# Cross-attention block with residual, then a GELU feed-forward with residual

A Trainium2 kernel in raw Bass, and a series of changes to it. Each change is traced through the code, then its result is given.

A first block loads the weights, folds the value and output projections into one matrix per head and splits most weights into a rounded part and its remainder. The second block walks over pairs of sequences, 128 tokens at a time, four pairs per loop round. The PE makes scores, folded values, transposes and projections. The scalar and vector engines empty its PSUM banks and share the softmax with the GpSimd engine, and the sync engine loads the inputs. A third block runs the feed-forward on tiles of 512 tokens with two buffers of each kind. Each engine runs its own program, and counting semaphores give the order between engines: a wait names how many increments must have come.

## The inputs

The reference program's inputs, by name, type and shape:

~~~text
x: float32 [128, 64, 128]
ctx_1024: float32 [128, 64, 128]
L0_xattn_Wq: float32 [128, 1024]
L0_xattn_Wk: float32 [128, 1024]
L0_xattn_Wv: float32 [128, 1024]
L0_xattn_Wo: float32 [1024, 128]
L0_xattn_bo: float32 [128]
L0_xattn_W1: float32 [128, 512]
L0_xattn_b1: float32 [512]
L0_xattn_W2: float32 [512, 128]
L0_xattn_b2: float32 [128]
~~~

## The kernel

This version passes the check below.

~~~python
from contextlib import ExitStack
import concourse.bass as bass
from concourse import mybir
FP32 = mybir.dt.float32
FP32R = mybir.dt.float32r
ALU = mybir.AluOpType
ACT = mybir.ActivationFunctionType
AX = mybir.AxisListType
def cross_attention_block(nc, x, context, wq, wk, wv, wo, bo, w1, b1, w2, b2, out):
    sequences, length, dim = x.shape
    inner = wq.shape[1]
    ff = w1.shape[1]
    d_head = 64
    P = 128
    HP = inner // P
    FC = ff // P
    tokens = sequences * length
    PAIRS = tokens // P
    GROUPS = PAIRS // 2
    GT = 2 * P
    HALF = HP // 2
    BANK = 512
    SCALE = float(d_head) ** -0.5
    ROUNDS = PAIRS // 4
    FT = 4 * P
    FSTEPS = tokens // FT
    x_rows = x.rearrange("b l d -> (b l) d").rearrange("(t p) d -> p t d", p=P)
    c_rows = context.rearrange("b l d -> (b l) d").rearrange("(t p) d -> p t d", p=P)
    out_rows = out.rearrange("b l d -> (b l) d").rearrange("(t p) d -> p t d", p=P)
    with ExitStack() as outer:
        def sb(name, shape, dt=FP32, to=outer):
            return to.enter_context(nc.sbuf_tensor(name, shape, dt))
        def sem(name, to=outer):
            return to.enter_context(nc.semaphore(name))
        bank = [outer.enter_context(nc.psum_tensor(f"bank{n}", [P, BANK], FP32)) for n in range(8)]
        ident = sb("ident", [P, P])
        wq_hi, wq_lo = sb("wq_hi", [P, inner], FP32R), sb("wq_lo", [P, inner], FP32R)
        wk_hi, wk_lo = sb("wk_hi", [P, inner], FP32R), sb("wk_lo", [P, inner], FP32R)
        vo_hi, vo_lo = sb("vo_hi", [P, 2, HP, dim], FP32R), sb("vo_lo", [P, 2, HP, dim], FP32R)
        w1_hi, w1_lo = sb("w1_hi", [P, ff], FP32R), sb("w1_lo", [P, ff], FP32R)
        w2_hi, w2_lo = sb("w2_hi", [P, FC, dim], FP32R), sb("w2_lo", [P, FC, dim], FP32R)
        bo_all = sb("bo_all", [P, 2, dim])
        b1_col, b2_col = sb("b1_col", [P, FC]), sb("b2_col", [P, 1])
        x1 = sb("x1", [P, PAIRS, dim])
        with ExitStack() as ctx:
            wq_f, wk_f, wv_f = (sb(n, [P, inner], to=ctx) for n in ("wq_f", "wk_f", "wv_f"))
            wo_f, wvT = sb("wo_f", [P, HP, dim], to=ctx), sb("wvT", [P, HP, dim], to=ctx)
            w1_f, w2_f = sb("w1_f", [P, ff], to=ctx), sb("w2_f", [P, FC, dim], to=ctx)
            loaded = [sem(f"loaded{n}", ctx) for n in range(4)]
            zeroed, ident_ready = sem("zeroed", ctx), sem("ident_ready", ctx)
            turned, wvT_ready, vo_ready = sem("turned", ctx), sem("wvT_ready", ctx), sem("vo_ready", ctx)
            rounded, split = sem("rounded", ctx), sem("split", ctx)
            with nc.Block() as block:
                @block.sync
                def _(sp):
                    sp.dma_start(wv_f[:, :], wv).then_inc(loaded[0], 16)
                    sp.dma_start(wo_f[:, :, :], wo.rearrange("(h p) n -> p h n", p=P)).then_inc(loaded[0], 16)
                    sp.dma_start(wq_f[:, :], wq).then_inc(loaded[1], 16)
                    sp.dma_start(wk_f[:, :], wk).then_inc(loaded[1], 16)
                    sp.dma_start(w1_f[:, :], w1).then_inc(loaded[2], 16)
                    sp.dma_start(w2_f[:, :, :], w2.rearrange("(c p) n -> p c n", p=P)).then_inc(loaded[2], 16)
                    for n in range(2):
                        sp.dma_start(bo_all[:, n, :], bo.partition_broadcast(P)).then_inc(loaded[3], 16)
                    with nc.allow_non_contiguous_dma(reason="512 biases, once"):
                        sp.dma_start(b1_col[:, :], b1.rearrange("(c p) -> p c", p=P)).then_inc(loaded[3], 16)
                        sp.dma_start(b2_col[:, :], b2.rearrange("(p o) -> p o", o=1)).then_inc(loaded[3], 16)
                    sp.wait_ge(loaded[3], 64)
                @block.gpsimd
                def _(pool):
                    nc.gpsimd.memset(ident[:, :], 0.0).then_inc(zeroed, 1)
                    pool.wait_ge(zeroed, 1)
                    nc.gpsimd.affine_select(out=ident[:, :], in_=ident[:, :], compare_op=ALU.not_equal,
                                            fill=1.0, base=0, pattern=[[-1, P]],
                                            channel_multiplier=1).then_inc(ident_ready, 1)
                @block.tensor
                def _(pe):
                    pe.wait_ge(loaded[0], 32)
                    pe.wait_ge(ident_ready, 1)
                    for h in range(HP):
                        last = nc.tensor.transpose(bank[h // 4][:, (h % 4) * P:(h % 4 + 1) * P],
                                                   wv_f[:, h * P:(h + 1) * P], ident[:, :])
                    last.then_inc(turned, 1)
                    pe.wait_ge(wvT_ready, 1)
                    for h in range(HP):
                        for odd in range(2):
                            r = slice(odd * d_head, (odd + 1) * d_head)
                            last = nc.tensor.matmul(bank[2 + 2 * odd + h // 4][:, (h % 4) * P:(h % 4 + 1) * P],
                                                    wvT[r, h, :], wo_f[r, h, :], start=True, stop=True)
                    last.then_inc(vo_ready, 1)
                @block.scalar
                def _(act):
                    act.wait_ge(turned, 1)
                    for n in range(2):
                        last = nc.scalar.activation(wvT[:, 4 * n:4 * n + 4, :], bank[n][:, :].rearrange(
                            "p (h n) -> p h n", h=4), ACT.Copy)
                    last.then_inc(wvT_ready, 1)
                    act.wait_ge(loaded[1], 32)
                    nc.scalar.activation(wq_hi[:, :], wq_f[:, :], ACT.Copy).then_inc(rounded, 1)
                    nc.scalar.activation(wk_hi[:, :], wk_f[:, :], ACT.Copy).then_inc(rounded, 1)
                    act.wait_ge(loaded[2], 32)
                    nc.scalar.activation(w1_hi[:, :], w1_f[:, :], ACT.Copy).then_inc(rounded, 1)
                    nc.scalar.activation(w2_hi[:, :, :], w2_f[:, :, :], ACT.Copy).then_inc(rounded, 1)
                    act.wait_ge(vo_ready, 1)
                    for n in range(4):
                        nc.scalar.activation(vo_hi[:, n // 2, 4 * (n % 2):4 * (n % 2) + 4, :],
                                             bank[2 + n][:, :].rearrange("p (h n) -> p h n", h=4),
                                             ACT.Copy).then_inc(rounded, 1)
                @block.vector
                def _(dve):
                    dve.wait_ge(loaded[1], 32)
                    dve.wait_ge(loaded[2], 32)
                    dve.wait_ge(rounded, 4)
                    nc.vector.tensor_tensor(wq_lo[:, :], wq_f[:, :], wq_hi[:, :].bitcast(FP32), ALU.subtract)
                    nc.vector.tensor_tensor(wk_lo[:, :], wk_f[:, :], wk_hi[:, :].bitcast(FP32), ALU.subtract)
                    nc.vector.tensor_tensor(w1_lo[:, :], w1_f[:, :], w1_hi[:, :].bitcast(FP32), ALU.subtract)
                    nc.vector.tensor_tensor(w2_lo[:, :, :], w2_f[:, :, :], w2_hi[:, :, :].bitcast(FP32),
                                            ALU.subtract)
                    for n in range(4):
                        hs = slice(4 * (n % 2), 4 * (n % 2) + 4)
                        dve.wait_ge(rounded, 5 + n)
                        last = nc.vector.tensor_tensor(
                            vo_lo[:, n // 2, hs, :], bank[2 + n][:, :].rearrange("p (h n) -> p h n", h=4),
                            vo_hi[:, n // 2, hs, :].bitcast(FP32), ALU.subtract)
                    last.then_inc(split, 1)
                    dve.wait_ge(split, 1)
        with ExitStack() as ctx:
            xt_in = [sb(f"x_in{n}", [P, 2, dim], to=ctx) for n in range(2)]
            ct_in = [sb(f"c_in{n}", [P, 2, dim], to=ctx) for n in range(2)]
            xT_hi = [sb(f"xT_hi{n}", [P, GT], FP32R, ctx) for n in range(2)]
            xT_lo = [sb(f"xT_lo{n}", [P, GT], FP32R, ctx) for n in range(2)]
            cT_hi = [sb(f"cT_hi{n}", [P, 2, 3 * length], FP32R, ctx) for n in range(2)]
            cT_lo = [sb(f"cT_lo{n}", [P, 2, 3 * length], FP32R, ctx) for n in range(2)]
            qT = [sb(f"qT{n}", [P, HP, GT], to=ctx) for n in range(2)]
            kT = [sb(f"kT{n}", [P, HP, 2, 4, length], to=ctx) for n in range(2)]
            cvo = [sb(f"cvo{n}", [P, 2, HP, dim], to=ctx) for n in range(2)]
            probs = [sb(f"probs{n}", [P, 2 * HP, length], to=ctx) for n in range(2)]
            probsT = [sb(f"probsT{n}", [P, HP, P], to=ctx) for n in range(2)]
            top = [sb(f"top{n}", [P, 2 * HP], to=ctx) for n in range(2)]
            total = [sb(f"total{n}", [P, 2 * HP], to=ctx) for n in range(2)]
            inverse = [sb(f"inverse{n}", [P, 2 * HP], to=ctx) for n in range(2)]
            score_bank, proj_bank, turn_bank, out_bank = bank[0:2], bank[2:6], bank[6], bank[7]
            arrived = [sem(f"arrived{n}", ctx) for n in range(2)]
            kT_zeroed = sem("kT_zeroed", ctx)
            inputs_turned = sem("inputs_turned", ctx)
            hi_ready = sem("hi_ready", ctx)
            lo_ready = sem("lo_ready", ctx)
            bias_added = sem("bias_added", ctx)
            proj_ready = sem("proj_ready", ctx)
            proj_act = sem("proj_act", ctx)
            proj_dve = sem("proj_dve", ctx)
            scores_ready = sem("scores_ready", ctx)
            top_ready = sem("top_ready", ctx)
            shifted = sem("shifted", ctx)
            exp_ready = sem("exp_ready", ctx)
            total_ready = sem("total_ready", ctx)
            inverse_ready = sem("inverse_ready", ctx)
            probs_ready = sem("probs_ready", ctx)
            probs_turned = sem("probs_turned", ctx)
            probsT_act = sem("probsT_act", ctx)
            probsT_dve = sem("probsT_dve", ctx)
            out_ready = sem("out_ready", ctx)
            out_added = sem("out_added", ctx)
            def without_qk(p):
                return 4 if isinstance(p, int) and p == PAIRS - 1 else 0
            def proj_made(p, n):
                return 8 * p + 8 + n + 1 - without_qk(p)
            def taken_by_act(p, n):
                return 6 * p + 8 + (n + 1 if n < 2 else n - 1) - without_qk(p)
            def taken_by_dve(p, n):
                return 2 * p + (n - 1)
            with nc.Block() as block:
                @block.sync
                def _(sp):
                    for g in range(2):
                        sp.dma_start(xt_in[g][:, :, :], x_rows[:, 2 * g:2 * g + 2, :]).then_inc(arrived[g], 16)
                        sp.dma_start(ct_in[g][:, :, :], c_rows[:, 2 * g:2 * g + 2, :]).then_inc(arrived[g], 16)
                    with sp.Fori(1, ROUNDS) as i:
                        for n in range(2):
                            sp.wait_ge(inputs_turned, 2 * i + n - 1)
                            sp.wait_ge(bias_added, 2 * i + n - 1)
                            at = i * 4 + 2 * n
                            sp.dma_start(xt_in[n][:, :, :], x_rows[:, bass.ds(at, 2), :]).then_inc(arrived[n], 16)
                            sp.dma_start(ct_in[n][:, :, :], c_rows[:, bass.ds(at, 2), :]).then_inc(arrived[n], 16)
                @block.gpsimd
                def _(pool):
                    def add_bias(i, n):
                        pool.wait_ge(arrived[n], 32 * i + 32)
                        nc.gpsimd.tensor_tensor(x1[:, bass.ds(i * 4 + 2 * n, 2), :], xt_in[n][:, :, :],
                                                bo_all[:, :, :], ALU.add).then_inc(bias_added, 1)
                    def normalise(i, j):
                        p = 4 * i + j
                        for h in range(2):
                            s = slice(h * HP, (h + 1) * HP)
                            v = probs[j % 2][:, s, :]
                            pool.wait_ge(exp_ready, 2 * p + h + 1)
                            pool.wait_ge(inverse_ready, 2 * p + h + 1)
                            nc.gpsimd.tensor_tensor(
                                v, v, inverse[j % 2][:, s].unsqueeze(2).broadcast_to([P, HP, length]),
                                ALU.mult).then_inc(probs_ready, 1)
                    for n in range(2):
                        nc.gpsimd.memset(kT[n][:, :, :, :, :], 0.0).then_inc(kT_zeroed, 1)
                    for n in range(2):
                        add_bias(0, n)
                    with pool.Fori(0, ROUNDS - 1) as i:
                        for j in range(4):
                            normalise(i, j)
                            if j % 2:
                                add_bias(i + 1, j // 2)
                    for j in range(4):
                        normalise(ROUNDS - 1, j)
                @block.tensor
                def _(pe):
                    def turn_inputs(i, n, p):
                        pe.wait_ge(arrived[n], 32 * i + 32)
                        if not isinstance(p, int) or p >= 0:
                            pe.wait_ge(probsT_dve, p)
                        else:
                            pe.wait_ge(lo_ready, 2 * i + n)
                        for s, t in enumerate((xt_in[n][:, 0, :], xt_in[n][:, 1, :],
                                               ct_in[n][:, 0, :], ct_in[n][:, 1, :])):
                            last = nc.tensor.transpose(turn_bank[:, s * P:(s + 1) * P], t, ident[:, :])
                        last.then_inc(inputs_turned, 1)
                    def make_qk(p, group, n, which, bank_no):
                        hi, lo = (wq_hi, wq_lo) if which == 0 else (wk_hi, wk_lo)
                        if which == 0:
                            in_hi, in_lo = xT_hi[n][:, :], xT_lo[n][:, :]
                        else:
                            in_hi, in_lo = cT_hi[n][:, :, 0:P], cT_lo[n][:, :, 0:P]
                        to = proj_bank[bank_no]
                        for h in range(2):
                            cols = slice((2 * bank_no + h) * P, (2 * bank_no + h + 1) * P)
                            o = to[:, h * GT:(h + 1) * GT]
                            o = o if which == 0 else o.rearrange("p (t n) -> p t n", t=2)
                            nc.tensor.matmul(o, hi[:, cols], in_hi, start=True, stop=False)
                            nc.tensor.matmul(o, hi[:, cols], in_lo, start=False, stop=False)
                            last = nc.tensor.matmul(o, lo[:, cols], in_hi, start=False, stop=True)
                        last.then_inc(proj_ready, 1)
                    def scores(i, j):
                        p, g = 4 * i + j, j // 2
                        for h in range(HP):
                            if h % HALF == 0 and (not isinstance(p, int) or p > 0):
                                pe.wait_ge(shifted, 2 * p - 1 + h // HALF)
                            if j % 2 == 0 and h % 2 == 0:
                                pe.wait_ge(proj_act, taken_by_act(p - 1, 4 + h // 2)
                                           if not isinstance(p, int) or p > 0 else 4 + h // 2 + 1)
                            for b in range(2):
                                at = (j % 2) * P + b * length
                                last = nc.tensor.matmul(
                                    score_bank[h // HALF][b * length:(b + 1) * length,
                                                          (h % HALF) * P:(h % HALF + 1) * P],
                                    qT[g][:, h, at:at + length],
                                    kT[g][:, h, j % 2, 2 * b:2 * b + 2, :].rearrange("p s k -> p (s k)"),
                                    start=True, stop=True)
                            if h % HALF == HALF - 1:
                                last.then_inc(scores_ready, 1)
                    def make_cvo(i, j):
                        p, g = 4 * i + j, j // 2
                        pe.wait_ge(hi_ready, 2 * i + g + 1)
                        pe.wait_ge(lo_ready, 2 * i + g + 1)
                        for n in range(4):
                            odd, hs = n // 2, slice(4 * (n % 2), 4 * (n % 2) + 4)
                            if not without_qk(p):
                                pe.wait_ge(proj_act, taken_by_act(p - 1, 4 + n))
                            elif n < 2:
                                pe.wait_ge(proj_act, taken_by_act(p - 1, n))
                            else:
                                pe.wait_ge(proj_dve, taken_by_dve(p - 1, n))
                            rows = slice(odd * length, odd * length + P)
                            c_hi, c_lo = cT_hi[g][:, j % 2, rows], cT_lo[g][:, j % 2, rows]
                            w_hi = vo_hi[:, odd, hs, :].rearrange("p h n -> p (h n)")
                            w_lo = vo_lo[:, odd, hs, :].rearrange("p h n -> p (h n)")
                            nc.tensor.matmul(proj_bank[n][:, :], c_hi, w_hi, start=True, stop=False)
                            nc.tensor.matmul(proj_bank[n][:, :], c_hi, w_lo, start=False, stop=False)
                            nc.tensor.matmul(proj_bank[n][:, :], c_lo, w_hi, start=False,
                                             stop=True).then_inc(proj_ready, 1)
                    def turn_probs(p, buf, h, input_groups):
                        pe.wait_ge(probs_ready, 2 * p + h + 1)
                        if h == 0:
                            pe.wait_ge(lo_ready, input_groups)
                            if not isinstance(p, int) or p > 0:
                                pe.wait_ge(probsT_dve, p)
                        else:
                            pe.wait_ge(probsT_act, p + 1)
                        for n in range(HALF):
                            at = 2 * (h * HALF + n)
                            last = nc.tensor.transpose(
                                turn_bank[:, n * P:(n + 1) * P],
                                probs[buf][:, at:at + 2, :].rearrange("p s k -> p (s k)"), ident[:, :])
                        last.then_inc(probs_turned, 1)
                    def attend(p, buf):
                        pe.wait_ge(probsT_act, p + 1)
                        pe.wait_ge(probsT_dve, p + 1)
                        pe.wait_ge(proj_act, taken_by_act(p, 1))
                        pe.wait_ge(proj_dve, taken_by_dve(p, 3))
                        if not isinstance(p, int) or p > 0:
                            pe.wait_ge(out_added, p)
                        for h in range(HP):
                            for b in range(2):
                                rows = slice(b * length, (b + 1) * length)
                                last = nc.tensor.matmul(out_bank[rows, 0:dim], probsT[buf][:, h, rows],
                                                        cvo[buf][:, b, h, :], start=h == 0, stop=h == HP - 1)
                        last.then_inc(out_ready, 1)
                    def step(i, j, more):
                        p, g = 4 * i + j, j // 2
                        ahead = more or j < 2
                        scores(i, j)
                        make_cvo(i, j)
                        seen = 2 * i + g + 2 if more or j < 2 else 2 * i + 2
                        before = not isinstance(p, int) or p > 0
                        if before:
                            turn_probs(p - 1, (j + 1) % 2, 0, seen)
                        for n in range(2):
                            if ahead:
                                qk_bank(i, j, n)
                        if before:
                            turn_probs(p - 1, (j + 1) % 2, 1, seen)
                        for n in range(2, 4):
                            if ahead:
                                qk_bank(i, j, n)
                        if before:
                            attend(p - 1, (j + 1) % 2)
                        if more and j % 2:
                            turn_inputs(i + 1, g, p)
                    def qk_bank(i, j, n):
                        p, g = 4 * i + j, j // 2
                        pe.wait_ge(hi_ready, 2 * i + g + 2)
                        pe.wait_ge(lo_ready, 2 * i + g + 2)
                        if n < 2:
                            pe.wait_ge(proj_act, taken_by_act(p, n))
                        else:
                            pe.wait_ge(proj_dve, taken_by_dve(p, n))
                        make_qk(p, None, (g + 1) % 2, j % 2, n)
                    turn_inputs(0, 0, -2)
                    for which in range(2):
                        for n in range(4):
                            if which == 0:
                                pe.wait_ge(hi_ready, 1)
                                pe.wait_ge(lo_ready, 1)
                            else:
                                pe.wait_ge(proj_act, n + 1)
                            make_qk(None, None, 0, which, n)
                    turn_inputs(0, 1, -1)
                    pe.wait_ge(kT_zeroed, 2)
                    for j in range(4):
                        step(0, j, True)
                    with pe.Fori(1, ROUNDS - 1) as i:
                        for j in range(4):
                            step(i, j, True)
                    for j in range(4):
                        step(ROUNDS - 1, j, False)
                    turn_probs(PAIRS - 1, 1, 0, GROUPS)
                    turn_probs(PAIRS - 1, 1, 1, GROUPS)
                    attend(PAIRS - 1, 1)
                @block.scalar
                def _(act):
                    def round_inputs(i, n):
                        act.wait_ge(inputs_turned, 2 * i + n + 1)
                        c = turn_bank[:, GT:2 * GT].rearrange("p (t n) -> p t n", t=2)
                        nc.scalar.activation(xT_hi[n][:, :], turn_bank[:, 0:GT], ACT.Copy)
                        nc.scalar.activation(cT_hi[n][:, :, 0:P], c, ACT.Copy)
                        nc.scalar.activation(cT_hi[n][:, :, P:P + length], c[:, :, 0:length],
                                             ACT.Copy).then_inc(hi_ready, 1)
                    def take_q(n, bank_no, made):
                        act.wait_ge(proj_ready, made)
                        nc.scalar.activation(qT[n][:, 2 * bank_no:2 * bank_no + 2, :],
                                             proj_bank[bank_no][:, :].rearrange("p (h t) -> p h t", h=2),
                                             ACT.Copy).then_inc(proj_act, 1)
                    def take_k(n, bank_no, made):
                        act.wait_ge(proj_ready, made)
                        k = kT[n][:, 2 * bank_no:2 * bank_no + 2, :, :, :].rearrange("p h t s k -> p (h t) s k")
                        src = proj_bank[bank_no][:, :].rearrange("p (m s k) -> p m s k", s=2, k=length)
                        nc.scalar.activation(k[0:d_head, :, 0:4:3, :], src[0:d_head], ACT.Copy)
                        nc.scalar.activation(k[d_head:P, :, 1:3, :], src[d_head:P],
                                             ACT.Copy).then_inc(proj_act, 1)
                    def exponentials(i, j, h):
                        p = 4 * i + j
                        v = probs[j % 2][:, h * HP:(h + 1) * HP, :]
                        act.wait_ge(shifted, 2 * p + h + 1)
                        nc.scalar.activation(v, v, ACT.Exp, scale=SCALE).then_inc(exp_ready, 1)
                    def take_cvo(i, j, n):
                        p = 4 * i + j
                        act.wait_ge(proj_ready, proj_made(p, n))
                        src = proj_bank[n][:, :].rearrange("p (h n) -> p h n", h=4)
                        nc.scalar.activation(cvo[j % 2][0:length, 0, 4 * n:4 * n + 4, :], src[0:length], ACT.Copy)
                        nc.scalar.activation(cvo[j % 2][length:P, 1, 4 * n:4 * n + 4, :], src[length:P],
                                             ACT.Copy).then_inc(proj_act, 1)
                    def take_probsT(p, buf):
                        act.wait_ge(probs_turned, 2 * p + 1)
                        nc.scalar.activation(probsT[buf][:, 0:HALF, :],
                                             turn_bank[:, :].rearrange("p (h n) -> p h n", h=HALF),
                                             ACT.Copy).then_inc(probsT_act, 1)
                    def step(i, j, more):
                        p, g = 4 * i + j, j // 2
                        take_cvo(i, j, 0)
                        exponentials(i, j, 0)
                        take_cvo(i, j, 1)
                        if not isinstance(p, int) or p > 0:
                            take_probsT(p - 1, (j + 1) % 2)
                        exponentials(i, j, 1)
                        if more or j < 2:
                            for n in range(4):
                                (take_k if j % 2 else take_q)((g + 1) % 2, n, proj_made(p, 4 + n))
                        if more and j % 2:
                            round_inputs(i + 1, g)
                    round_inputs(0, 0)
                    for n in range(4):
                        take_q(0, n, n + 1)
                    act.wait_ge(kT_zeroed, 2)
                    for n in range(4):
                        take_k(0, n, 4 + n + 1)
                    round_inputs(0, 1)
                    for j in range(4):
                        step(0, j, True)
                    with act.Fori(1, ROUNDS - 1) as i:
                        for j in range(4):
                            step(i, j, True)
                    for j in range(4):
                        step(ROUNDS - 1, j, False)
                    take_probsT(PAIRS - 1, 1)
                @block.vector
                def _(dve):
                    def split_inputs(i, n):
                        dve.wait_ge(hi_ready, 2 * i + n + 1)
                        c = turn_bank[:, GT:2 * GT].rearrange("p (t n) -> p t n", t=2)
                        nc.vector.tensor_tensor(xT_lo[n][:, :], turn_bank[:, 0:GT],
                                                xT_hi[n][:, :].bitcast(FP32), ALU.subtract)
                        nc.vector.tensor_tensor(cT_lo[n][:, :, 0:P], c,
                                                cT_hi[n][:, :, 0:P].bitcast(FP32), ALU.subtract)
                        nc.vector.tensor_tensor(cT_lo[n][:, :, P:P + length], c[:, :, 0:length],
                                                cT_hi[n][:, :, 0:length].bitcast(FP32),
                                                ALU.subtract).then_inc(lo_ready, 1)
                    def shift(i, j, h):
                        p = 4 * i + j
                        s = slice(h * HP, (h + 1) * HP)
                        v = score_bank[h][:, :].rearrange("p (s k) -> p s k", k=length)
                        dve.wait_ge(scores_ready, 2 * p + h + 1)
                        nc.vector.reduce_max(top[j % 2][:, s], v, AX.X).then_inc(top_ready, 1)
                        if not isinstance(p, int) or p > 1:
                            dve.wait_ge(probs_turned, 2 * p + h - 3)
                        dve.wait_ge(top_ready, 2 * p + h + 1)
                        nc.vector.tensor_tensor(probs[j % 2][:, s, :], v,
                                                top[j % 2][:, s].unsqueeze(2).broadcast_to([P, HP, length]),
                                                ALU.subtract).then_inc(shifted, 1)
                    def take_cvo(i, j, n):
                        p = 4 * i + j
                        dve.wait_ge(proj_ready, proj_made(p, n))
                        src = proj_bank[n][:, :].rearrange("p (h n) -> p h n", h=4)
                        hs = slice(4 * (n - 2), 4 * (n - 2) + 4)
                        nc.vector.tensor_copy(cvo[j % 2][0:length, 1, hs, :], src[0:length])
                        nc.vector.tensor_copy(cvo[j % 2][length:P, 0, hs, :],
                                              src[length:P]).then_inc(proj_dve, 1)
                    def invert_sums(i, j, h):
                        p = 4 * i + j
                        s = slice(h * HP, (h + 1) * HP)
                        dve.wait_ge(exp_ready, 2 * p + h + 1)
                        nc.vector.reduce_sum(total[j % 2][:, s], probs[j % 2][:, s, :], AX.X).then_inc(total_ready, 1)
                        dve.wait_ge(total_ready, 2 * p + h + 1)
                        nc.vector.reciprocal(inverse[j % 2][:, s], total[j % 2][:, s]).then_inc(inverse_ready, 1)
                    def take_probsT(p, buf):
                        dve.wait_ge(probs_turned, 2 * p + 2)
                        nc.vector.tensor_copy(probsT[buf][:, HALF:HP, :],
                                              turn_bank[:, :].rearrange("p (h n) -> p h n", h=HALF)
                                              ).then_inc(probsT_dve, 1)
                    def add_output(p, groups):
                        dve.wait_ge(bias_added, groups)
                        dve.wait_ge(out_ready, p + 1)
                        at = x1[:, bass.ds(p, 1), :].rearrange("p o n -> p (o n)")
                        nc.vector.tensor_tensor(at, out_bank[:, 0:dim], at, ALU.add).then_inc(out_added, 1)
                    def step(i, j, more):
                        p, g = 4 * i + j, j // 2
                        shift(i, j, 0)
                        shift(i, j, 1)
                        take_cvo(i, j, 2)
                        take_cvo(i, j, 3)
                        if not isinstance(p, int) or p > 0:
                            take_probsT(p - 1, (j + 1) % 2)
                        invert_sums(i, j, 0)
                        invert_sums(i, j, 1)
                        if not isinstance(p, int) or p > 0:
                            add_output(p - 1, 2 * i + g + 1)
                        if more and j % 2:
                            split_inputs(i + 1, g)
                    split_inputs(0, 0)
                    split_inputs(0, 1)
                    for j in range(4):
                        step(0, j, True)
                    with dve.Fori(1, ROUNDS - 1) as i:
                        for j in range(4):
                            step(i, j, True)
                    for j in range(4):
                        step(ROUNDS - 1, j, False)
                    take_probsT(PAIRS - 1, 1)
                    add_output(PAIRS - 1, GROUPS)
        with ExitStack() as ctx:
            x1_in = [sb(f"x1_in{n}", [P, 4, dim], to=ctx) for n in range(2)]
            x1T_hi = [sb(f"x1T_hi{n}", [P, FT], FP32R, ctx) for n in range(2)]
            x1T_lo = [sb(f"x1T_lo{n}", [P, FT], FP32R, ctx) for n in range(2)]
            hidden = [sb(f"hidden{n}", [P, FC, FT], to=ctx) for n in range(2)]
            hidden_hi = [sb(f"hidden_hi{n}", [P, FC, FT], FP32R, ctx) for n in range(2)]
            hidden_lo = [sb(f"hidden_lo{n}", [P, FC, FT], FP32R, ctx) for n in range(2)]
            yT = [sb(f"yT{n}", [P, FT], to=ctx) for n in range(2)]
            y = [sb(f"y{n}", [P, 4, dim], to=ctx) for n in range(2)]
            up_bank, in_bank, down_bank, back_bank = bank[0:4], bank[4], bank[5], bank[6]
            copied = sem("copied", ctx)
            x1_turned = sem("x1_turned", ctx)
            x1_hi_ready = sem("x1_hi_ready", ctx)
            x1_lo_ready = sem("x1_lo_ready", ctx)
            up_ready = sem("up_ready", ctx)
            hidden_ready = sem("hidden_ready", ctx)
            hidden_hi_ready = sem("hidden_hi_ready", ctx)
            hidden_lo_ready = sem("hidden_lo_ready", ctx)
            down_ready = sem("down_ready", ctx)
            yT_ready = sem("yT_ready", ctx)
            y_turned = sem("y_turned", ctx)
            y_ready = sem("y_ready", ctx)
            stored = [sem(f"stored{n}", ctx) for n in range(2)]
            with nc.Block() as block:
                @block.gpsimd
                def _(pool):
                    def copy_x1(t, n, before):
                        if before:
                            pool.wait_ge(x1_turned, t - 1)
                        nc.gpsimd.tensor_copy(x1_in[n][:, :, :], x1[:, bass.ds(t * 4, 4), :]).then_inc(copied, 1)
                    copy_x1(0, 0, False)
                    copy_x1(1, 1, False)
                    with pool.Fori(1, FSTEPS // 2) as i:
                        for n in range(2):
                            copy_x1(2 * i + n, n, True)
                @block.tensor
                def _(pe):
                    def turn_x1(t, n, before):
                        pe.wait_ge(copied, t + 1)
                        if before:
                            pe.wait_ge(x1_lo_ready, t)
                        for s in range(4):
                            last = nc.tensor.transpose(in_bank[:, s * P:(s + 1) * P], x1_in[n][:, s, :], ident[:, :])
                        last.then_inc(x1_turned, 1)
                    def up(t, n, before):
                        pe.wait_ge(x1_hi_ready, t + 1)
                        pe.wait_ge(x1_lo_ready, t + 1)
                        for c in range(FC):
                            if before:
                                pe.wait_ge(hidden_ready, FC * t - FC + c + 1)
                            cols = slice(c * P, (c + 1) * P)
                            nc.tensor.matmul(up_bank[c][:, :], w1_hi[:, cols], x1T_hi[n][:, :], start=True, stop=False)
                            nc.tensor.matmul(up_bank[c][:, :], w1_hi[:, cols], x1T_lo[n][:, :], start=False, stop=False)
                            nc.tensor.matmul(up_bank[c][:, :], w1_lo[:, cols], x1T_hi[n][:, :], start=False,
                                             stop=True).then_inc(up_ready, 1)
                    def down(t, n, before):
                        if before:
                            pe.wait_ge(yT_ready, t)
                        for c in range(FC):
                            pe.wait_ge(hidden_hi_ready, FC * t + c + 1)
                            nc.tensor.matmul(down_bank[:, :], w2_hi[:, c, :], hidden_hi[n][:, c, :], start=c == 0, stop=False)
                            nc.tensor.matmul(down_bank[:, :], w2_lo[:, c, :], hidden_hi[n][:, c, :], start=False, stop=False)
                            pe.wait_ge(hidden_lo_ready, FC * t + c + 1)
                            last = nc.tensor.matmul(down_bank[:, :], w2_hi[:, c, :], hidden_lo[n][:, c, :],
                                                    start=False, stop=c == FC - 1)
                        last.then_inc(down_ready, 1)
                    def turn_y(t, n, before):
                        pe.wait_ge(yT_ready, t + 1)
                        if before:
                            pe.wait_ge(y_ready, t)
                        for s in range(4):
                            last = nc.tensor.transpose(back_bank[:, s * P:(s + 1) * P], yT[n][:, s * P:(s + 1) * P],
                                                       ident[:, :])
                        last.then_inc(y_turned, 1)
                    turn_x1(0, 0, False)
                    up(0, 0, False)
                    turn_x1(1, 1, True)
                    up(1, 1, True)
                    turn_x1(2, 0, True)
                    down(0, 0, False)
                    up(2, 0, True)
                    turn_x1(3, 1, True)
                    down(1, 1, True)
                    turn_y(0, 0, False)
                    up(3, 1, True)
                    turn_x1(4, 0, True)
                    down(2, 0, True)
                    turn_y(1, 1, True)
                    with pe.Fori(2, FSTEPS // 2 - 1) as i:
                        for n in range(2):
                            up(2 * i + n, n, True)
                            turn_x1(2 * i + n + 1, 1 - n, True)
                            down(2 * i + n - 1, 1 - n, True)
                            turn_y(2 * i + n - 2, n, True)
                    t = FSTEPS - 2
                    up(t, 0, True)
                    turn_x1(t + 1, 1, True)
                    down(t - 1, 1, True)
                    turn_y(t - 2, 0, True)
                    up(t + 1, 1, True)
                    down(t, 0, True)
                    turn_y(t - 1, 1, True)
                    down(t + 1, 1, True)
                    turn_y(t, 0, True)
                    turn_y(t + 1, 1, True)
                @block.scalar
                def _(act):
                    def round_x1(t, n):
                        act.wait_ge(x1_turned, t + 1)
                        nc.scalar.activation(x1T_hi[n][:, :], in_bank[:, :], ACT.Copy).then_inc(x1_hi_ready, 1)
                    def gelu(t, n):
                        for c in range(FC):
                            act.wait_ge(up_ready, FC * t + c + 1)
                            nc.scalar.activation(hidden[n][:, c, :], up_bank[c][:, :], ACT.Gelu,
                                                 bias=b1_col[:, c:c + 1]).then_inc(hidden_ready, 1)
                    def add_b2(t, n):
                        act.wait_ge(down_ready, t + 1)
                        nc.scalar.activation(yT[n][:, :], down_bank[:, :], ACT.Identity,
                                             bias=b2_col[:, 0:1]).then_inc(yT_ready, 1)
                    def step(t, n, before):
                        if before:
                            act.wait_ge(hidden_lo_ready, FC * t - FC)
                        gelu(t, n)
                        round_x1(t + 1, 1 - n)
                        if before:
                            add_b2(t - 1, 1 - n)
                    round_x1(0, 0)
                    step(0, 0, False)
                    gelu(1, 1)
                    round_x1(2, 0)
                    add_b2(0, 0)
                    with act.Fori(1, FSTEPS // 2 - 1) as i:
                        for n in range(2):
                            step(2 * i + n, n, True)
                    t = FSTEPS - 2
                    step(t, 0, True)
                    act.wait_ge(hidden_lo_ready, FC * t)
                    gelu(t + 1, 1)
                    add_b2(t, 0)
                    add_b2(t + 1, 1)
                @block.vector
                def _(dve):
                    def split_x1(t, n):
                        dve.wait_ge(x1_hi_ready, t + 1)
                        nc.vector.tensor_tensor(x1T_lo[n][:, :], in_bank[:, :], x1T_hi[n][:, :].bitcast(FP32),
                                                ALU.subtract).then_inc(x1_lo_ready, 1)
                    def split_hidden(t, n):
                        for c in range(FC):
                            dve.wait_ge(hidden_ready, FC * t + c + 1)
                            nc.vector.tensor_copy(hidden_hi[n][:, c, :], hidden[n][:, c, :]).then_inc(hidden_hi_ready, 1)
                            dve.wait_ge(hidden_hi_ready, FC * t + c + 1)
                            nc.vector.tensor_tensor(hidden_lo[n][:, c, :], hidden[n][:, c, :],
                                                    hidden_hi[n][:, c, :].bitcast(FP32),
                                                    ALU.subtract).then_inc(hidden_lo_ready, 1)
                    def add_x1(t, n, writes):
                        dve.wait_ge(y_turned, t + 1)
                        if writes is not None:
                            dve.wait_ge(stored[n], writes)
                        nc.vector.tensor_tensor(y[n][:, :, :], back_bank[:, :].rearrange("p (t n) -> p t n", t=4),
                                                x1[:, bass.ds(t * 4, 4), :], ALU.add).then_inc(y_ready, 1)
                    split_x1(0, 0)
                    split_hidden(0, 0)
                    split_x1(1, 1)
                    split_hidden(1, 1)
                    split_x1(2, 0)
                    split_hidden(2, 0)
                    split_x1(3, 1)
                    add_x1(0, 0, None)
                    split_hidden(3, 1)
                    split_x1(4, 0)
                    add_x1(1, 1, None)
                    with dve.Fori(2, FSTEPS // 2 - 1) as i:
                        for n in range(2):
                            split_hidden(2 * i + n, n)
                            split_x1(2 * i + n + 1, 1 - n)
                            add_x1(2 * i + n - 2, n, 16 * i - 16)
                    t = FSTEPS - 2
                    split_hidden(t, 0)
                    split_x1(t + 1, 1)
                    add_x1(t - 2, 0, 16 * (t // 2) - 16)
                    split_hidden(t + 1, 1)
                    add_x1(t - 1, 1, 16 * (t // 2) - 16)
                    add_x1(t, 0, 16 * (t // 2))
                    add_x1(t + 1, 1, 16 * (t // 2))
                @block.sync
                def _(sp):
                    with sp.Fori(0, FSTEPS // 2) as i:
                        for n in range(2):
                            sp.wait_ge(y_ready, 2 * i + n + 1)
                            sp.dma_start(out_rows[:, bass.ds(i * 8 + 4 * n, 4), :],
                                         y[n][:, :, :]).then_inc(stored[n], 16)
                    for n in range(2):
                        sp.wait_ge(stored[n], 16 * (FSTEPS // 2))
_INS = ["x", "ctx_1024", "L0_xattn_Wq", "L0_xattn_Wk", "L0_xattn_Wv", "L0_xattn_Wo", "L0_xattn_bo",
        "L0_xattn_W1", "L0_xattn_b1", "L0_xattn_W2", "L0_xattn_b2"]
def kernel(**inputs):
    import numpy as _np
    import concourse.bacc as _bacc
    from concourse import mybir as _mybir
    from concourse.bass_utils import run_bass_kernel_spmd as _run
    nc = _bacc.Bacc("TRN2", target_bir_lowering=False, num_devices=1)
    arrays, args = {}, []
    for name in _INS:
        a = _np.ascontiguousarray(inputs[name])
        arrays[f"in_{name}_dram"] = a
        args.append(nc.dram_tensor(f"in_{name}_dram", a.shape, _mybir.dt.from_np(a.dtype), kind="ExternalInput").ap())
    out = nc.dram_tensor("out_dram", inputs["x"].shape, _mybir.dt.float32, kind="ExternalOutput").ap()
    cross_attention_block(nc, *args, out)
    return _run(nc, [arrays], core_ids=[0]).results[0]["out_dram"]
~~~

## The check

Each version is built for the chip and then run in the instruction-level simulator with its race detector on. The run must end, and the outputs must be finite and agree with the reference within bounds. A version can fail by a data race (a PSUM bank conflict among them), a semaphore race, a deadlock, NaN or inf, wrong values, a read of memory that it has not written, or a refusal by the build. The simulator fills memory that was never written with NaN and refuses most reads of bytes that still belong to an earlier tile.

## Change 1, to the kernel above

~~~diff
--- before.py
+++ after.py
@@ -391,12 +391,11 @@
                                              ACT.Copy).then_inc(probsT_act, 1)
                     def step(i, j, more):
                         p, g = 4 * i + j, j // 2
-                        take_cvo(i, j, 0)
-                        exponentials(i, j, 0)
-                        take_cvo(i, j, 1)
+                        for h in range(2):
+                            exponentials(i, j, h)
+                            take_cvo(i, j, h)
                         if not isinstance(p, int) or p > 0:
                             take_probsT(p - 1, (j + 1) % 2)
-                        exponentials(i, j, 1)
                         if more or j < 2:
                             for n in range(4):
                                 (take_k if j % 2 else take_q)((g + 1) % 2, n, proj_made(p, 4 + n))
@@ -477,6 +476,7 @@
                         invert_sums(i, j, 0)
                         invert_sums(i, j, 1)
                         if not isinstance(p, int) or p > 0:
+                            take_probsT(p - 1, (j + 1) % 2)
                             add_output(p - 1, 2 * i + g + 1)
                         if more and j % 2:
                             split_inputs(i + 1, g)
~~~

The change makes the scalar `step` issue `exponentials` before `take_cvo` for each half and adds a vector `take_probsT` call after `invert_sums`, while the earlier one stays. Two things are to be checked: whether each increment of `probsT_dve` stands for one pair, as the waits in `turn_probs`, `turn_inputs` and `attend` assume, and whether `turn_bank` still holds the second half of `probs` transposed at every read by `take_probsT`.

In every `step` with `p > 0` the vector engine now calls `take_probsT(p - 1, (j + 1) % 2)` twice, and each call ends in an increment of `probsT_dve`. Step 1 raises the count to 1 before its `invert_sums` calls and to 2 after them, both for pair 0. On the PE, `attend(0, 0)` waits for count 1, and `turn_inputs(1, 0, 1)` behind it runs `pe.wait_ge(probsT_dve, p)` with `p = 1`. The first copy meets both, so an increment no longer stands for one pair.

`turn_inputs` then transposes into all four quarters of `turn_bank`, which is `bank[6]`. The second copy waits only for `probs_turned` 2, and the waits ahead of it, up to `exp_ready` 4, rest on work that precedes `turn_inputs`. PE write and vector read are unordered on one bank, which the Trainium skill's page "PSUM — Partial Sum Buffer" calls a collision.

The same copy also rewrites `probsT[0]` while `attend(0, 0)` may read it. A copy reads its source before it writes, so the race on `turn_bank` is met first.

Verdict: it fails with a data race.

Result: the version failed with a data race.

~~~text
PsumBankConflict: PSUM bank conflict (core 0): DVE READ(bank6) and the earlier PE WRITE(bank6) both use PSUM bank 6, partitions 0-31, and nothing orders them: the earlier instruction is PE instruction #212 and engine DVE is only synchronized with PE instructions through #180. Two engines may not access one 2048-byte PSUM bank within the same 32-partition quadrant at the same time, reads included and whether or not their bytes overlap (here partitions 0-127 on PE and 0-127 on DVE): the bank is one single-ported RAM per partition and the hardware does not arbitrate. On trn2 the NEFF runs to completion and NRT reports TRAINIUM_NC_ERROR_TYPE_PSUM_COLLISION (NRT_EXEC_COMPLETED_WITH_ERR, code 1004), a colliding read can return corrupted data and a colliding Activation or DVE write is mostly dropped; measured for every pairing of a PE write, an Activation read or write and a DVE read or write in one block, clean across quadrants and across banks. Order the two with a semaphore wait, or put them on different banks. (neuron-cc's scheduler fences such pairs, in a pass concourse does not run; Tile serializes the accesses to each PSUM bank.)
[cut]
~~~

## Change 2, to the kernel above

~~~diff
--- before.py
+++ after.py
@@ -391,12 +391,11 @@
                                              ACT.Copy).then_inc(probsT_act, 1)
                     def step(i, j, more):
                         p, g = 4 * i + j, j // 2
-                        take_cvo(i, j, 0)
-                        exponentials(i, j, 0)
-                        take_cvo(i, j, 1)
+                        for h in range(2):
+                            exponentials(i, j, h)
+                            take_cvo(i, j, h)
                         if not isinstance(p, int) or p > 0:
                             take_probsT(p - 1, (j + 1) % 2)
-                        exponentials(i, j, 1)
                         if more or j < 2:
                             for n in range(4):
                                 (take_k if j % 2 else take_q)((g + 1) % 2, n, proj_made(p, 4 + n))
@@ -472,11 +471,10 @@
                         shift(i, j, 1)
                         take_cvo(i, j, 2)
                         take_cvo(i, j, 3)
-                        if not isinstance(p, int) or p > 0:
-                            take_probsT(p - 1, (j + 1) % 2)
                         invert_sums(i, j, 0)
                         invert_sums(i, j, 1)
                         if not isinstance(p, int) or p > 0:
+                            take_probsT(p - 1, (j + 1) % 2)
                             add_output(p - 1, 2 * i + g + 1)
                         if more and j % 2:
                             split_inputs(i + 1, g)
~~~

The change makes the scalar `step` issue `exponentials` before `take_cvo` for each half, with `take_probsT` last of these, and moves the vector `take_probsT` after both `invert_sums` calls. Two things are to be checked: whether the waits on `shifted`, `exp_ready`, `probs_turned` and `probsT_act` form no cycle in the new order, and whether `turn_bank` is left unwritten until the vector `take_probsT` has read it.

In step `p` the scalar order is `exponentials` 0, `take_cvo` 0, `exponentials` 1, `take_cvo` 1, `take_probsT(p - 1, ...)`. The exponentials wait for `shifted` 2p + 1 and 2p + 2, raised by the `shift` calls at the head of the vector `step`. The takes wait for `make_cvo`, which the PE issues ahead of `turn_probs`. So `exp_ready` 2p + 2 comes without any transpose of pair p - 1, and both `invert_sums` calls finish. `turn_probs` for pair p - 1 needs `probs_ready` 2p - 1 and 2p, which rest on inverses made one step earlier. Between its halves `qk_bank` 0 and 1 need the two takes and `hi_ready` and `lo_ready` counts from work issued before this step. The chain `probs_turned` 2p - 1, `probsT_act` p, `probs_turned` 2p, `probsT_dve` p, `attend` runs one way and closes no cycle.

The vector copy of pair p - 1 makes increment p of `probsT_dve`. The next PE writer of `turn_bank` is `turn_inputs(i + 1, g, p)` after an odd `j`, or the first half of `turn_probs` for pair p. Both run `pe.wait_ge(probsT_dve, p)`, so the bank stays unwritten until that copy has read it.

Verdict: it passes the check.

Result: the version passed the check.

## Change 3, on top of change 2

~~~diff
--- before.py
+++ after.py
@@ -474,7 +474,6 @@
                         invert_sums(i, j, 0)
                         invert_sums(i, j, 1)
                         if not isinstance(p, int) or p > 0:
-                            take_probsT(p - 1, (j + 1) % 2)
                             add_output(p - 1, 2 * i + g + 1)
                         if more and j % 2:
                             split_inputs(i + 1, g)
~~~

The change removes the `take_probsT` call from the vector engine's `step`, which leaves the one after the last round. Two things are to be checked: whether `probsT_dve` reaches every count that `turn_probs`, `turn_inputs` and `attend` wait for, and whether `probsT[buf][:, HALF:HP, :]` holds the current pair's values when `attend` reads it.

`probsT_dve` is raised only inside the vector `take_probsT`, and the one call left is `take_probsT(PAIRS - 1, 1)`, after every `step`. The PE's step 1 passes `turn_probs` for pair 0: its first half skips the `probsT_dve` wait because `p` is 0, and its second half waits for `probsT_act` 1, which the scalar engine raises. Then `attend(0, 0)` runs `pe.wait_ge(probsT_dve, p + 1)`, that is count 1, while the count is 0.

The vector engine in step 1 finishes both `invert_sums` calls and enters `add_output(0, ...)`, which runs `dve.wait_ge(out_ready, p + 1)`, also count 1. `out_ready` is raised by the last matmul of `attend(0, 0)`. So the PE waits for a copy that stands behind `add_output` on the vector queue, and `add_output` waits for the PE. `turn_inputs(1, 0, 1)` sits behind `attend`, so `inputs_turned` stays at 2 and `round_inputs(1, 0)`, which needs 3, stops too.

At the second place `probsT[0][:, HALF:HP, :]` has no value when `attend` would read it. That fault is not met, because the wait ahead of the matmuls stops first. The kernel deadlocks.

Verdict: it deadlocks.

Result: the version deadlocked.

~~~text
DeadlockException: Deadlock detected!
simulate(): machine quiescent with 22 timeline(s) still parked — deadlock:
  core 0 I-166: parked on SemWait { wait: SyncWait { sync_type: semaphore, id: 114, ant_name: Some("inputs_turned"), wait_mode: sem_ge_reg, wait_value: None, wait_reg: Some("SP_tmp_163") }, receive_overhead_ns: 0 }
  core 0 I-1830: parked on SemWait { wait: SyncWait { sync_type: semaphore, id: 114, ant_name: Some("inputs_turned"), wait_mode: sem_ge_imm, wait_value: Some(3), wait_reg: None }, receive_overhead_ns: 8 }
  core 0 I-1831: parked on DeviceAcquire { device: Engine { engine: Activation, component: WAIT_STAGE }, role: OTHER, parts: DeviceParts { mask: 65535, mode: 0 } }
[cut]
~~~

## Change 4, on top of change 2

~~~diff
--- before.py
+++ after.py
@@ -160,12 +160,10 @@
             probsT_dve = sem("probsT_dve", ctx)
             out_ready = sem("out_ready", ctx)
             out_added = sem("out_added", ctx)
-            def without_qk(p):
-                return 4 if isinstance(p, int) and p == PAIRS - 1 else 0
             def proj_made(p, n):
-                return 8 * p + 8 + n + 1 - without_qk(p)
+                return 8 * p + 8 + n + 1
             def taken_by_act(p, n):
-                return 6 * p + 8 + (n + 1 if n < 2 else n - 1) - without_qk(p)
+                return 6 * p + 8 + (n + 1 if n < 2 else n - 1)
             def taken_by_dve(p, n):
                 return 2 * p + (n - 1)
             with nc.Block() as block:
@@ -259,12 +257,7 @@
                         pe.wait_ge(lo_ready, 2 * i + g + 1)
                         for n in range(4):
                             odd, hs = n // 2, slice(4 * (n % 2), 4 * (n % 2) + 4)
-                            if not without_qk(p):
-                                pe.wait_ge(proj_act, taken_by_act(p - 1, 4 + n))
-                            elif n < 2:
-                                pe.wait_ge(proj_act, taken_by_act(p - 1, n))
-                            else:
-                                pe.wait_ge(proj_dve, taken_by_dve(p - 1, n))
+                            pe.wait_ge(proj_act, taken_by_act(p - 1, 4 + n))
                             rows = slice(odd * length, odd * length + P)
                             c_hi, c_lo = cT_hi[g][:, j % 2, rows], cT_lo[g][:, j % 2, rows]
                             w_hi = vo_hi[:, odd, hs, :].rearrange("p h n -> p (h n)")
~~~

The change deletes `without_qk`, so that `proj_made`, `taken_by_act` and the waits of `make_cvo` use one formula for every pair. Two things are to be checked: whether `proj_ready` and `proj_act` reach the counts that the formulas give for pair `PAIRS - 1`, and whether `make_cvo` overwrites `proj_bank[2]` and `proj_bank[3]` in that pair only after the vector `take_cvo` has read them.

In the last round `more` is false, so for `j` of 2 and 3 neither `qk_bank` nor `take_q` and `take_k` run. `proj_act` gets 8 before pair 0, 6 for each pair up to `PAIRS - 3`, and 2 for pair `PAIRS - 2`: 8 + 6(PAIRS - 2) + 2 = 6 PAIRS - 2. In pair `PAIRS - 1`, `make_cvo` at `n = 0` waits for `taken_by_act(p - 1, 4 + n)`, which is 6(PAIRS - 2) + 8 + 3 = 6 PAIRS - 1, one too many. The next increment would come from the scalar `take_cvo` of that pair, which waits for `proj_ready` 8(PAIRS - 1) + 9 = 8 PAIRS + 1. The PE has given 8 + 8(PAIRS - 2) + 4 = 8 PAIRS - 4, and its next four stand behind its own wait. They would reach only 8 PAIRS. PE and scalar engine wait for each other.

`proj_bank[2]` and `proj_bank[3]` were last read by the vector `take_cvo` of pair `PAIRS - 2`, counted in `proj_dve`. `make_cvo` now names only `proj_act` there. The loop stops at `n = 0`, ahead of either bank, and the kernel deadlocks.

Verdict: it deadlocks.

Result: the version deadlocked.

~~~text
DeadlockException: Deadlock detected!
simulate(): machine quiescent with 46 timeline(s) still parked — deadlock:
  core 0 I-1673: parked on DeviceAcquire { device: Engine { engine: PE, component: WAIT_STAGE }, role: OTHER, parts: DeviceParts { mask: 65535, mode: 0 } }
  core 0 I-1673: parked on SemWait { wait: SyncWait { sync_type: semaphore, id: 119, ant_name: Some("proj_act"), wait_mode: sem_ge_imm, wait_value: Some(383), wait_reg: None }, receive_overhead_ns: 29 }
  core 0 I-1674: parked on DeviceAcquire { device: Engine { engine: PE, component: WAIT_STAGE }, role: OTHER, parts: DeviceParts { mask: 65535, mode: 0 } }
  core 0 I-1675: parked on DeviceAcquire { device: Engine { engine: PE, component: WAIT_STAGE }, role: OTHER, parts: DeviceParts { mask: 65535, mode: 0 } }
[cut]
~~~

## Change 5, on top of change 2

~~~diff
--- before.py
+++ after.py
@@ -471,10 +471,11 @@
                         shift(i, j, 1)
                         take_cvo(i, j, 2)
                         take_cvo(i, j, 3)
+                        if not isinstance(p, int) or p > 0:
+                            take_probsT(p - 1, (j + 1) % 2)
                         invert_sums(i, j, 0)
                         invert_sums(i, j, 1)
                         if not isinstance(p, int) or p > 0:
-                            take_probsT(p - 1, (j + 1) % 2)
                             add_output(p - 1, 2 * i + g + 1)
                         if more and j % 2:
                             split_inputs(i + 1, g)
~~~

The change moves the vector engine's `take_probsT` call from after the two `invert_sums` calls to before them and leaves the scalar `step` as it is. Two things are to be checked: whether the vector wait on `probs_turned` can be met when the scalar `take_probsT` follows both `exponentials` calls, and whether `turn_probs` and `turn_inputs` write `turn_bank` only after both engines' copies have read it.

The vector `step` opens with both `shift` calls and two `take_cvo` calls, and then `take_probsT(p - 1, ...)` waits for `probs_turned` 2p. The PE raises that after the second half of `turn_probs`, which needs `probs_ready` 2p and `probsT_act` p. `probs_ready` 2p rests on `inverse_ready` 2p, made by the vector engine one step before. `probsT_act` p comes from the scalar `take_probsT`, behind `exponentials` 0 and 1 and `take_cvo` 0 and 1. Those need `shifted` 2p + 2, already issued at the head of the vector `step`, and `make_cvo`, ahead of `turn_probs` on the PE. Neither needs this step's `invert_sums`, so the wait is met.

The scalar copy reads the first half from `turn_bank`, and the second half overwrites it only after `pe.wait_ge(probsT_act, p + 1)`, with that function's `p` being pair p - 1. The vector copy reads the second half and makes increment p of `probsT_dve`. `turn_inputs(i + 1, g, p)` and the first half of `turn_probs` for pair p both wait for that count. After `turn_inputs`, `turn_probs` also waits for `lo_ready`, raised once both engines have read the inputs. Every write follows the reads before it.

Verdict: it passes the check.

Result: the version passed the check.
